# A change to a kernel

A Trainium2 kernel in raw Bass. Each change is traced through the code before it is run; then its result is given, and at the end why.

## The inputs

The reference program's inputs, by name, type and shape:

~~~text
x: float32 [8, 2048, 64]
adj: int32 [2048, 2048]
L0_gnn_W_w: float32 [64, 64]
L0_gnn_W_b: float32 [64]
L0_gnn_a: float32 [128, 2048]
L1_gnn_Wh: float32 [4, 64, 64]
L1_gnn_bh: float32 [4, 64]
L1_gnn_Wo: float32 [64, 256]
L1_gnn_bo: float32 [64]
L1_gnn_gamma: float32 [64]
L1_gnn_beta: float32 [64]
~~~

## The kernel

This version passes the check below. Parts that the changes do not touch are left out, as marked.

~~~python
from contextlib import ExitStack, contextmanager
import concourse.bass as bass
from concourse import mybir
ALU = mybir.AluOpType
ACT = mybir.ActivationFunctionType
AX = mybir.AxisListType
F32 = mybir.dt.float32
F16 = mybir.dt.float16
BF16 = mybir.dt.bfloat16
I32 = mybir.dt.int32
U32 = mybir.dt.uint32
P = 128
B, N, D = 8, 2048, 64
H = 4
NT = N // P
BD = B * D
BANK = 512
# ... lines 18 to 23 left out
G = 4
# ... lines 25 to 29 left out
def build(nc, x, adj, w0, b0, a, wh, bh, wo, bo, gamma, beta, out):
    ctx = ExitStack()
    with ctx:
        def sb(name, shape, dt):
            return ctx.enter_context(nc.sbuf_tensor(name, shape, dt))
# ... lines 35 to 37 left out
        def sem(name):
            if name not in made:
                made[name] = ctx.enter_context(nc.semaphore(name))
            return made[name]
# ... lines 42 to 44 left out
        mask = sb("mask", [P, NT * N], BF16)
        xs = sb("xs", [P, B * NT * D], F32)
        x_btc = xs[:, :].rearrange("p (b t c) -> p b t c", b=B, t=NT)
        ident = sb("ident", [P, P], F32)
        ident16 = sb("ident16", [P, P], BF16)
        off_diagonal = sb("off_diagonal", [P, P], BF16)
        ident_h = sb("ident_h", [P, P], F16)
        node_on = sb("node_on", [P, NT], F32)
        w0T2 = sb("w0T2", [P, P], F32)
        w16 = sb("w16", [P, 2, 2, H * D], F16)
        bh_rows = sb("bh_rows", [P, H, D], F32)
        rows = sb("rows", [P, 4, D], F32)
        hsum = sb("hsum", [P, BD], F32)
        s1 = sb("s1", [P, NT, B], F32)
        half_neg = sb("half_neg", [P, NT], F32)
        operands = sb("operands", [P, 3, 2, N], F16)
        hi_lo = operands[:, 0]
        lo_hi = operands[:, 1]
        bias = operands[:, 2].rearrange("p u n -> p (u n)").bitcast(F32).rearrange("p (i d) -> p i d", d=D)
        v_parts = sb("v_parts", [P, 2, NT * P], F16)
        scores = sb("scores", [P, 2, N], F32)
        probs = sb("probs", [P, 2, N], F32)
        probsT = sb("probsT", [P, 2, 2, 4, BANK], F16)
        probsT_hi, probsT_lo = probsT[:, 0], probsT[:, 1]
        low = sb("low", [P, 2, N], F16)
        outs = sb("outs", [P, 2, NT * D], F32)
        scratch = sb("scratch", [P, NT * D], F32)
        neg_max0 = sb("neg_max0", [P, 2], F32)
# ... lines 73 to 79 stand in the diff
        a_in = v_parts[:, :, :].rearrange("p u n -> p (u n)").bitcast(F32)
        work = probsT[:, 0].rearrange("p a k n -> p (a k n)").bitcast(F32).rearrange("p (k n) -> p k n", k=4)
        work2 = outs[:, :, :].rearrange("p u n -> p (u n)").rearrange("p (k n) -> p k n", k=4)
        h32 = low[:, :, :].rearrange("p u n -> p (u n)").bitcast(F32)
        aT = probsT[:, 1].rearrange("p a k n -> p (a k n)").bitcast(F32).rearrange("p (t f) -> p t f", t=NT)
        a_work = (work, h32.rearrange("p (k n) -> p k n", k=4))
# ... lines 86 to 92 stand in the diff
        shifted_max = sb("shifted_max", [P, 2], F32)
        ps = ctx.enter_context(nc.psum_tensor("ps", [P, 8, BANK], F32))
        block = ctx.enter_context(nc.Block())
        def pair(ap):
            return ap.rearrange("p (b c) -> p b c", c=D)
        def unrolled(eng, step, first, count, pause=None, whole=False):
            second = first == LAYER1
            def run(i, p, fresh=False):
# ... lines 101 to 108 left out
            last = first + count - 1
# ... lines 110 to 124 left out
        def strided(eng, first, end, by):
            with eng.Fori(first // by, end // by) as i:
                yield i * by
        def col(ap, i, w=1):
            return ap[:, i * w:(i + 1) * w] if isinstance(i, int) else ap[:, bass.ts(i, w)]
        def gate(eng, name):
            eng.sem_inc(sem(f"{name}_gate"), 1)
        def since(eng, s, n):
            if not (isinstance(n, int) and n <= 0):
                eng.wait_ge(s, n)
# ... lines 135 to 150 left out
        def h2_part(w, part):
            return h2_parts(w).rearrange("p (s k d) -> p s k d", s=G, k=2)[:, :, part, :]
# ... lines 153 to 162 left out
        def h_parts(w):
            return stage16(probs, w // 2, w % 2 * H * G * P, H * G * P)
        def hT_parts(w):
            return probsT[:, w // 2, w % 2].rearrange("p k n -> p (k n)")
        def banks16(bank, n):
            return ps[:, bank:bank + n, :].rearrange("p a n -> p (a n)").bitcast(F16)
        def within(k):
# ... lines 170 to 176 stand in the diff
            return (g - u) * 8 + 16
        def out_slot(tt):
            return ps[:, 6 + tt // 4 % 2, tt % 4 * D:(tt % 4 + 1) * D]
        def products(u):
            return ps[:, 2 + 2 * u:4 + 2 * u, :].rearrange("p a n -> p (a n)").rearrange("p (s h d) -> p s h d", s=G, h=H)
        def by_tiles(parts, part):
            return parts.rearrange("p (h s k d) -> p s h k d", h=H, s=G, k=2)[:, :, :, part, :]
# ... lines 184 to 189 left out
        def over_features(ap):
            return ap.rearrange("p (t o) -> p t o", o=1).to_broadcast([P, NT, D])
        def parameter(k):
            return rows[:, k:k + 1, :].to_broadcast([P, NT, D])
        def x1_of(b):
            return col(xs, b, NT * D)
        def y_of(b):
            return (hi_lo[:, 0].bitcast(F32), lo_hi[:, 0].bitcast(F32), v_parts[:, 0].bitcast(F32), operands[:, 2, 1].bitcast(F32),
                    hi_lo[:, 1].bitcast(F32), lo_hi[:, 1].bitcast(F32), outs[:, 0], outs[:, 1])[b]
# ... lines 199 to 202 left out
        def squares(b):
            return scores[:, 0, b % 2 * NT * D:(b % 2 + 1) * NT * D]
# ... lines 205 to 209 left out
        def group_bank(k):
            return ps[:, 6 + k % 2, 0:4 * D]
        def group_out(held, k):
            return outs[:, held, k * 4 * D:(k + 1) * 4 * D]
        def group_squares(k):
            return operands[:, 2, 0, k % 2 * 8 * D:(k % 2 + 1) * 8 * D].bitcast(F32)
        def over_four(ap):
            return ap.rearrange("p (t o) -> p t o", o=1).to_broadcast([P, 4, D])
        def once(eng, made, n):
            eng.wait_ge(sem(f"n_{made}"), n)
        @block.sync
        def _(sp):
            sp.dma_start(w_nat[0:D, 0:D], w0).then_inc(sem("weights_loaded"), 16)
            sp.dma_start(w_nat[:, D:3 * D].rearrange("p (k c) -> p k c", k=2),
                         wh.rearrange("(k h) d c -> (h d) k c", k=2)).then_inc(sem("weights_loaded"), 16)
            sp.dma_start(w_nat[0:D, 3 * D:7 * D], wo).then_inc(sem("weights_loaded"), 16)
# ... lines 226 to 252 stand in the diff
                             h_d[:, bass.ts(b, H), w * G * P:(w + 1) * G * P],
                             h_parts(w).rearrange("p (h n) -> p h n", h=H)).then_inc(sem(f"h_stored{w}"), 16)
            def store_hT(b, w):
                sp.wait_ge(sem("p1_hT_a"), b * 4 + w + 1)
                sp.wait_ge(sem("p1_hT_b"), b * 4 + w + 1)
                sp.dma_start((hT_d[b * H * P:(b + 1) * H * P, w * G * P:(w + 1) * G * P] if isinstance(b, int) else
                              hT_d[bass.ts(b, H * P), w * G * P:(w + 1) * G * P]).rearrange("(h q) n -> q h n", h=H),
# ... lines 260 to 266 left out
            def load_part(i, parity, k):
                s = sem(f"operands{parity}")
                if k == 3:
                    sp.dma_start(v_parts[:, parity, :], h_d[:, i, :] if isinstance(i, int) else h_d[:, bass.ds(i, 1), :]).then_inc(s, 16)
# ... lines 271 to 273 left out
                sp.dma_start(to[row:row + rows_, parity, :],
                             hT_d[at:at + rows_, :] if isinstance(i, int) else hT_d[bass.ds(at, rows_), :]).then_inc(s, 16)
# ... lines 276 to 286 left out
            def store_z(i, p, base=0):
                sp.wait_ge(sem("out_copied"), i * 4 + 4)
                gate(sp, "sp")
                sp.dma_start(z_d[:, i - base, :] if isinstance(i, int) else z_d[:, bass.ds(i - base, 1), :], outs[:, p, :]).then_inc(sem(f"z_stored{p}"), 16)
            def tile_step(g, i, t, p, back, second):
                u = t % 2
                for half in range(2):
                    if back(2):
                        sp.wait_ge(sem(f"low{half}"), g - 1)
                        gate(sp, "sp")
                        if half == 0:
                            since(sp, sem("weighed"), g - 3)
                            gate(sp, "sp")
                        w = slice(half * N // 2, (half + 1) * N // 2)
                        sp.dma_start_transpose(lowT[:, u, w].rearrange("p (c q) -> p c q", q=P), low[:, u, w]).then_inc(sem(f"low_turned{half}{u}"), 16)
# ... lines 302 to 319 left out
            def load_z(b, w):
                sp.dma_start(z_parts(w).bitcast(F32).rearrange("p (h n) -> p h n", h=H),
                             z_d[:, b * H:(b + 1) * H, w * G * D:(w + 1) * G * D] if isinstance(b, int) else
                             z_d[:, bass.ts(b, H), w * G * D:(w + 1) * G * D]).then_inc(sem(f"z_in{w}"), 16)
# ... lines 324 to 351 left out
            for u in range(2):
                for half in range(2):
                    sp.wait_ge(sem(f"low_turned{half}{u}"), turns(LAYER1 * NT - 2 + u, u))
# ... lines 355 to 371 left out
            unrolled(sp, tile_step, LAYER1, B)
            sp.wait_ge(sem("scores1"), INSTANCES * NT)
            for b in (4, 5):
                load_y(b)
            for b in (0, 1, 2, 3, 4, 5, 7, 6):
                once(sp, f"done{b}", 1)
                sp.dma_start(out[b].rearrange("(p t) c -> p (t c)", t=NT), x1_of(b)).then_inc(sem("out_stored"), 16)
# ... lines 379 to 384 stand in the diff
            pool.memset(w0T2[:, :], 0.0).then_inc(sem("w0T2_cleared"), 1)
            pool.memset(shifted[0:1, :], 0.0).then_inc(sem("shift_cleared"), 1)
            pool.wait_ge(sem("pool_const"), 3)
            pool.affine_select(out=ident[:, :], in_=ident[:, :], compare_op=ALU.not_equal, fill=1.0,
                               base=0, pattern=[[-1, P]], channel_multiplier=1).then_inc(sem("pool_const"), 1)
            pool.memset(node_on[0:1, 0:1], 0.0).then_inc(sem("pool_const"), 1)
            pool.wait_ge(sem("pool_const"), 5)
# ... lines 392 to 404 stand in the diff
                since(pool, sem("x1_done"), i - 1)
                pool.tensor_tensor(small[:, 3, w], small[:, 2, w], half_neg[:, 0:B], ALU.pow).then_inc(sem("a_rstd"), 1)
            pool.wait_ge(sem("x1_done"), NT)
            def part_step(k, u):
                since(pool, sem("p1_xT"), k - 1)
                gate(pool, "pool")
                x1 = col(xs, k, G * D).rearrange("p (s c) -> p s c", s=G)
                pool.tensor_copy(x_parts(u)[:, :, 0, :], x1).then_inc(sem("x1_hi"), 1)
                pool.wait_ge(sem("x1_hi"), k + 1)
                gate(pool, "pool")
                pool.tensor_tensor(x_parts(u)[:, :, 1, :], x1, x_parts(u)[:, :, 0, :], ALU.subtract).then_inc(sem("x1_lo"), 1)
            pool.tensor_copy(bias.rearrange("p (b h) d -> p b (h d)", h=H),
                             bh_rows[:, :, :].rearrange("p (o h) d -> p o (h d)", o=1).to_broadcast([P, B, H * D])).then_inc(sem("bias_made"), 1)
            def mask_step(t):
                m = col(mask, t, N)
                pool.tensor_scalar(m, m, -1.0, MASKED_SCORE, ALU.add, ALU.mult).then_inc(sem("mask_scaled"), 1)
                pool.wait_ge(sem("mask_scaled"), t + 1)
                gate(pool, "pool")
                d = mask[:, t * (N + P):t * (N + P) + P]
                pool.tensor_tensor(d, d, off_diagonal[:, :], ALU.mult).then_inc(sem("mask_ready"), 1)
# ... lines 425 to 428 left out
            def tile_step(g, i, t, p, back, second):
                u = 1 - t % 2
                if back(1):
                    pool.wait_ge(sem("exp_done"), g)
                    gate(pool, "pool")
                    for half in range(2):
                        if back(3):
                            pool.wait_ge(sem(f"low_turned{half}{u}"), turns(g - 3, u))
                            gate(pool, "pool")
                        w = slice(half * N // 2, (half + 1) * N // 2)
                        pool.tensor_tensor(low[:, u, w], probs[:, u, w], high[:, u, w], ALU.subtract).then_inc(sem(f"low{half}"), 1)
            unrolled(pool, tile_step, 0, LAYER1)
            with pool.Fori(0, B) as b:
                pool.tensor_tensor(by_tile(x1_of(b)), by_tile(x1_of(b)), parameter(3), ALU.add).then_inc(sem("beta_added"), 1)
            unrolled(pool, tile_step, LAYER1, B)
            def scale_y(b):
                if b < 6:
                    pool.wait_ge(sem(f"y_loaded{b}"), 16)
                once(pool, "root", 1 if b < 7 else 2)
                pool.tensor_tensor(by_tile(y_of(b)), by_tile(y_of(b)), over_features(ln_of(2, b)), ALU.mult).then_inc(sem("n_scaled"), 1)
            for b in range(B):
                scale_y(b)
        @block.tensor
        def _(pe):
# ... lines 453 to 523 stand in the diff
                for s in range(G):
                    last = pe.transpose(banks16(u, 1)[:, s * P:(s + 1) * P],
                                        x_parts(u).rearrange("p s k c -> p s (k c)")[:, s, :], ident_h[:, :])
                last.then_inc(sem("p1_xT"), 1)
            def turn_h(k, w):
                pe.wait_ge(sem("p1_lo"), k + 1)
                since(pe, sem("p1_hT_a"), k)
                since(pe, sem("p1_hT_b"), k)
                for c in range(H * G):
                    last = pe.transpose(banks16(6, 2)[:, c * P:(c + 1) * P], h_parts(w)[:, c * P:(c + 1) * P], ident_h[:, :])
                last.then_inc(sem("p1_hT"), 1)
            def p1_step(k, w, b):
                u = w % 2
                pe.wait_ge(sem("p1_xT_copied"), k + 1)
                since(pe, sem("p1_lo"), k - 1)
                for s in range(G):
                    o = ps[:, 2 + 2 * u + s // 2, (s % 2) * H * D:(s % 2 + 1) * H * D]
                    for part in range(2):
                        last = pe.matmul(o, xT_parts(u)[:, s * P:(s + 1) * P], w16[:, 0, part, :], start=(part == 0), stop=(part == 1))
                last.then_inc(sem("p1_h"), 1)
# ... lines 544 to 553 left out
            def tile_step(g, i, t, p, back, second):
# ... lines 555 to 557 left out
                if live and t == 0:
                    pe.wait_ge(sem(f"operands{p}"), (i - p) * (8 * OPERAND_DMAS) + 16 * OPERAND_DMAS)
# ... lines 560 to 567 left out
                for half in range(2):
                    if live:
                        since(pe, sem(f"masked{half}"), g)
# ... lines 571 to 574 left out
                        scored.then_inc(sem(f"scores{half}"), 1)
                    if turning:
                        if half == 0:
                            pe.wait_ge(sem("exp_done"), g - 1)
                        since(pe, sem(f"high_copied{half}"), g - 2)
# ... lines 580 to 582 left out
                        flipped.then_inc(sem(f"turned{half}"), 1)
                if back(3):
                    old, held, tt = back(3)
                    if tt % 4 == 0:
                        since(pe, sem("out_copied"), old * 4 + tt // 4 - 1)
# ... lines 588 to 595 left out
            def turn_z(k, w):
                u = w % 2
                pe.wait_ge(sem(f"z_in{w}"), (k - w) * 4 + 16)
                since(pe, sem("p2_zT_a"), k - 1)
                since(pe, sem("p2_zT_b"), k - 1)
                for c in range(H * G):
                    last = pe.transpose(banks16(2 * u, 2)[:, c * P:(c + 1) * P], z_parts(w)[:, c * P:(c + 1) * P], ident_h[:, :])
                last.then_inc(sem("p2_zT"), 1)
            def turn_h2(k, w):
                u = w % 2
                pe.wait_ge(sem("p2_lo"), k + 1)
                since(pe, sem("p2_hT"), k - 1)
                for s in range(G):
                    last = pe.transpose(banks16(6 + u, 1)[:, s * P:(s + 1) * P], h2_parts(w)[:, s * P:(s + 1) * P], ident_h[:, :])
                last.then_inc(sem("p2_turned"), 1)
            def p2_step(k, w, b):
# ... lines 612 to 616 left out
                since(pe, sem("p2_lo"), k - 1)
                for s in range(G):
                    for h in range(H):
                        for part in range(2):
                            last = pe.matmul(ps[:, 4 + u, s * D:(s + 1) * D], zT_parts(u)[:, (h * G + s) * P:(h * G + s + 1) * P],
                                             w16[:, 1, part, h * D:(h + 1) * D],
                                             start=(h == 0 and part == 0), stop=(h == H - 1 and part == 1))
                last.then_inc(sem("p2_h"), 1)
                if within(k - 1):
                    turn_h2(k - 1, (w + 3) % 4)
            turn_z(0, 0)
            quads(pe, p2_step)
            turn_h2(UNITS - 1, 3)
# ... lines 630 to 648 stand in the diff
                for b in range(B):
                    scaled = act.activation(x_btc[:, b, i, :], pair(centred(i))[:, b, :], ACT.Copy, scale=sm[:, 3, b:b + 1])
                scaled.then_inc(sem("x1_done"), 1)
            for i in range(NT):
                if i % 2 == 0 and i:
                    normalize(i - 2)
                    normalize(i - 1)
                act.wait_ge(sem("a_centred"), i + 1)
                since(act, sem("a_ssq"), i - 1)
# ... lines 658 to 660 left out
            def copy_xT(k, u):
                act.wait_ge(sem("p1_xT"), k + 1)
                since(act, sem("p1_h"), k - 1)
                act.copy(xT_parts(u), banks16(u, 1)[:, 0:G * P]).then_inc(sem("p1_xT_copied"), 1)
            def copy_hT(k, w):
                act.wait_ge(sem("p1_hT"), k + 1)
                since(act, sem(f"hT_stored{w}"), stores(k, w))
                act.copy(hT_parts(w)[:, 0:2 * G * P], banks16(6, 1)).then_inc(sem("p1_hT_a"), 1)
            def p1_step(k, w, b):
                u = w % 2
                act.wait_ge(sem("p1_h"), k + 1)
                since(act, sem("p1_hT"), k - 1)
                since(act, sem(f"h_stored{w}"), stores(k, w))
                act.copy(by_tiles(h_parts(w), 0), products(u)).then_inc(sem("p1_hi"), 1)
# ... lines 675 to 681 left out
            def tile_step(g, i, t, p, back, second):
                u = t % 2
                if back(1):
# ... lines 685 to 689 left out
                    since(act, sem("turned1"), g - 2)
                    since(act, sem("low1"), g - 2)
                    act.activation(probs[:, 1 - u, :], scores[:, 1 - u, :], ACT.Exp, bias=shifted_max[:, 1 - u:2 - u], scale=-1.0,
                                   accum_out=row_sum[:, held, tt:tt + 1]).then_inc(sem("exp_done"), 1)
                if group_at(back, 5, second) and not second:
                    old, held, k, n = group_at(back, 5, second)
                    act.wait_ge(sem("out_biased"), n)
                    act.activation(group_bank(k), group_tmp(k), ACT.Copy, scale=0.2).then_inc(sem("out_fifth"), 1)
                if group_at(back, 6, second) and not second:
                    old, held, k, n = group_at(back, 6, second)
                    act.wait_ge(sem("out_leaky"), n)
                    if k == 0:
                        since(act, sem(f"z_stored{held}"), (old - held) * 8)
                    act.copy(z_halves(held, k, 0), by_tile(group_bank(k))).then_inc(sem("out_high"), 1)
                if second and group_at(back, 5, second):
                    old, held, k, n = group_at(back, 5, second)
                    act.wait_ge(sem("n_biased"), n)
                    act.activation(group_bank(k), group_out(held, k), ACT.Copy, scale=0.2).then_inc(sem("n_fifth"), 1)
# ... lines 708 to 711 left out
                if back(2):
# ... lines 713 to 717 left out
                    since(act, sem("high_weighed"), g - 3)
                    act.wait_ge(sem("turned1"), g - 1)
                    act.copy(highT[:, u, N // 2:N], high_bank(1)).then_inc(sem("high_copied1"), 1)
            unrolled(act, tile_step, 0, LAYER1)
            def copy_zT(k, u):
                act.wait_ge(sem("p2_zT"), k + 1)
                since(act, sem("p2_h"), k - 1)
                act.copy(zT_parts(u)[:, 0:2 * G * P], banks16(2 * u, 1)).then_inc(sem("p2_zT_a"), 1)
            def p2_step(k, w, b):
# ... lines 727 to 730 left out
                since(act, sem("p2_turned"), k - 1)
                since(act, sem(f"h2_stored{w}"), (k - w) * 4)
                act.copy(h2_part(w, 0), ps[:, 4 + u, 0:G * D].rearrange("p (s d) -> p s d", s=G)).then_inc(sem("p2_hi"), 1)
# ... lines 734 to 741 left out
            def scale_x(b):
                once(act, "root2", b // 4 + 1)
                for t in range(NT):
                    w = slice(t * D, (t + 1) * D)
                    scaled = act.activation(x1_of(b)[:, w], sum_of(b)[:, w], ACT.Copy, scale=ln_of(5, b)[:, t:t + 1])
# ... lines 747 to 749 left out
            scale_x(0)
            square_x(5)
            scale_x(1)
            square_x(6)
            scale_x(2)
            square_x(7)
            scale_x(3)
# ... lines 757 to 764 stand in the diff
                dve.tensor_copy(w0T2[k * D:(k + 1) * D, k * D:(k + 1) * D], ps[0:D, 0, 0:D]).then_inc(sem("weights_copied"), 1)
            for k, wT in enumerate((ps[0:D, 0, D:D + H * D], ps[0:D, 1, 0:H * D])):
                for half in range(2):
                    w = slice(half * D, (half + 1) * D)
                    dve.tensor_copy(w16[w, k, 0, :], wT).then_inc(sem("w16_hi"), 1)
                dve.wait_ge(sem("w16_hi"), 2 * k + 2)
# ... lines 771 to 796 stand in the diff
                v, sm = i % 2, small[:, :, i % 2 * B:(i % 2 + 1) * B]
                dve.wait_ge(sem("a_squared"), i + 1)
                dve.tensor_reduce(sm[:, 2, :], pair(a_work[v][:, 3, :]), AX.X, ALU.add).then_inc(sem("a_ssq"), 1)
            def variance(i):
                sm = small[:, :, i % 2 * B:(i % 2 + 1) * B]
# ... lines 802 to 812 stand in the diff
                for i, w, sm in both:
                    dve.wait_ge(sem("s2_made"), i + 1)
                    dve.tensor_tensor(sm[:, 1, :], sm[:, 0, :], s1[:, i, :], ALU.add).then_inc(sem("s_sum"), 1)
                for i, w, sm in both:
                    dve.wait_ge(sem("s_sum"), i + 1)
                    dve.tensor_scalar(sm[:, 1, :], sm[:, 1, :], node_on[:, i:i + 1], None, ALU.mult).then_inc(sem("s_made"), 1)
                for i, w, sm in both:
                    dve.wait_ge(sem("s_made"), i + 1)
                    dve.tensor_tensor(pair(w[:, 0, :]), pair(hsum[:, :]), over(sm[:, 1, :]), ALU.mult).then_inc(sem("hp"), 1)
                if i0:
                    for i in (i0 - 2, i0 - 1):
                        spread(i)
                    for i in (i0 - 2, i0 - 1):
                        variance(i)
                for i, w, sm in both:
                    dve.wait_ge(sem("hp"), i + 1)
                    dve.scalar_tensor_tensor(w[:, 1, :], w[:, 0, :], 0.01, w[:, 0, :], ALU.mult, ALU.max).then_inc(sem("hp_leaky"), 1)
                for i, w, sm in both:
                    dve.wait_ge(sem("hp_leaky"), i + 1)
                    dve.tensor_tensor(pair(w[:, 1, :]), pair(w[:, 1, :]), x_btc[:, :, i, :], ALU.add).then_inc(sem("a_y"), 1)
                for i, w, sm in both:
                    dve.wait_ge(sem("a_y"), i + 1)
                    dve.tensor_reduce(sm[:, 0, :], pair(w[:, 1, :]), AX.X, ALU.add).then_inc(sem("a_mean"), 1)
                for i, w, sm in both:
                    dve.wait_ge(sem("a_mean"), i + 1)
                    since(dve, sem("x1_done"), i - 3)
                    dve.scalar_tensor_tensor(pair(centred(i)), over(sm[:, 0, :]), -1.0 / D, pair(w[:, 1, :]),
                                             ALU.mult, ALU.add).then_inc(sem("a_centred"), 1)
# ... lines 841 to 844 left out
            def copy_hT(k, w):
                dve.wait_ge(sem("p1_hT"), k + 1)
                since(dve, sem(f"hT_stored{w}"), stores(k, w))
                dve.tensor_copy(hT_parts(w)[:, 2 * G * P:4 * G * P], banks16(7, 1)).then_inc(sem("p1_hT_b"), 1)
            def p1_step(k, w, b):
                u = w % 2
                dve.wait_ge(sem("p1_hi"), k + 1)
                dve.tensor_tensor(by_tiles(h_parts(w), 1), products(u), by_tiles(h_parts(w), 0), ALU.subtract).then_inc(sem("p1_lo"), 1)
# ... lines 853 to 856 left out
            def tile_step(g, i, t, p, back, second):
                u = t % 2
                for c in range(2):
                    if t < NT:
                        dve.wait_ge(sem(f"scores{c}"), g + 1)
                        if c == 0:
                            since(dve, sem("exp_done"), g - 1)
# ... lines 864 to 871 left out
                if t < NT:
                    dve.wait_ge(sem("masked1"), g + 1)
                    dve.tensor_scalar(shifted_max[:, u:u + 1], neg_max[:, u:u + 1], LOG_SCALE, None, ALU.add).then_inc(sem("max_shifted"), 1)
                if back(2):
# ... lines 876 to 878 left out
                    since(dve, sem("high_weighed"), g - 3)
# ... lines 880 to 882 left out
                    dve.tensor_copy(highT[:, u, 0:N // 2], high_bank(0)).then_inc(sem("high_copied0"), 1)
# ... lines 884 to 887 left out
                if back(4) and back(4)[2] % 4 == 3:
# ... lines 889 to 892 left out
                    if k == 0 and second:
                        gate(dve, "dve")
                        since(dve, sem(f"z_stored{held}"), (old - held) * 8)
# ... lines 896 to 905 left out
            def split_z(back, second):
# ... lines 907 to 910 left out
                if group_at(back, 7, second):
                    old, held, k, n = group_at(back, 7, second)
                    dve.wait_ge(sem("out_high"), n)
                    dve.tensor_tensor(z_halves(held, k, 1), by_tile(group_bank(k)), z_halves(held, k, 0), ALU.subtract).then_inc(sem("out_copied"), 1)
            def normalize(back, second):
# ... lines 916 to 919 left out
                if group_at(back, 6, second):
# ... lines 921 to 923 left out
                    dve.tensor_reduce(total, by_tile(group_bank(k)), AX.X, ALU.add).then_inc(sem("n_sum"), 1)
                    dve.wait_ge(sem("n_sum"), n)
                    dve.scalar_tensor_tensor(by_tile(group_bank(k)), over_four(total), -1.0 / D, by_tile(group_bank(k)), ALU.mult, ALU.add).then_inc(sem("n_centred"), 1)
                if group_at(back, 7, second):
                    old, held, k, n = group_at(back, 7, second)
                    dve.wait_ge(sem("n_squared"), n)
                    dve.tensor_tensor(by_tile(group_out(held, k)), by_tile(group_bank(k)),
                                      rows[:, 2:3, :].to_broadcast([P, 4, D]), ALU.mult).then_inc(sem("out_copied"), 1)
                if group_at(back, 9, second):
# ... lines 933 to 936 left out
                    dve.tensor_reduce(ln[:, 1, first:first + 4] if isinstance(old, int) else ln[:, 1, bass.ds(first, 4)],
                                      by_tile(group_squares(k)), AX.X, ALU.add).then_inc(sem("n_ssq"), 1)
# ... lines 939 to 941 left out
            def copy_zT(k, u):
                dve.wait_ge(sem("p2_zT"), k + 1)
                since(dve, sem("p2_h"), k - 1)
                dve.tensor_copy(zT_parts(u)[:, 2 * G * P:4 * G * P], banks16(2 * u + 1, 1)).then_inc(sem("p2_zT_b"), 1)
            def copy_h2T(k, w):
                u = w % 2
                dve.wait_ge(sem("p2_turned"), k + 1)
                since(dve, sem(f"h2T_stored{w}"), (k - w) * 4)
                dve.tensor_copy(h2T_parts(w), banks16(6 + u, 1)[:, 0:G * P]).then_inc(sem("p2_hT"), 1)
            def p2_step(k, w, b):
# ... lines 952 to 955 left out
                dve.tensor_tensor(h2_part(w, 1), ps[:, 4 + u, 0:G * D].rearrange("p (s d) -> p s d", s=G), h2_part(w, 0),
                                  ALU.subtract).then_inc(sem("p2_lo"), 1)
# ... lines 958 to 962 left out
            def centre_x(b):
# ... lines 964 to 966 left out
                dve.tensor_tensor(x2, y_of(b), x1_of(b), ALU.add).then_inc(sem("n_added"), 1)
                once(dve, "added", b + 1)
                dve.tensor_reduce(ln_of(3, b), by_tile(x2), AX.X, ALU.add).then_inc(sem("n_sum2"), 1)
                once(dve, "sum2", b + 1)
                dve.scalar_tensor_tensor(by_tile(x2), over_features(ln_of(3, b)), -1.0 / D, by_tile(x2), ALU.mult, ALU.add).then_inc(sem("n_centred2"), 1)
            def spread_x(b):
                once(dve, "squared2", b + 1)
                dve.tensor_reduce(ln_of(4, b), by_tile(squares(b)), AX.X, ALU.add).then_inc(sem("n_ssq2"), 1)
# ... lines 975 to 994 left out
            def scale_x(b):
                once(dve, "root2", 2)
                dve.tensor_tensor(by_tile(x1_of(b)), by_tile(x1_of(b)), over_features(ln_of(5, b)), ALU.mult).then_inc(sem(f"n_done{b}"), 1)
# ... lines 998 to 1028 left out
~~~

## The check

Each version is built for the chip and then run in the instruction-level simulator with its race detector on. The run must end, and the outputs must be finite and agree with the reference within bounds. A version can fail by a data race, a semaphore race, a deadlock, NaN or inf, wrong values, a read of memory that it has not written, or a refusal by the build. The simulator fills memory that was never written with NaN and refuses most reads of bytes that still belong to an earlier tile.

## Change 1, to the kernel above

~~~diff
--- before.py
+++ after.py
@@ -73,7 +73,8 @@
         neg_max = sb("neg_max", [P, 2], F32)
         row_sum = sb("row_sum", [P, 2, NT], F32)
         row_inv = sb("row_inv", [P, 2, NT], F32)
-        adj_slot = scores[:, :, :].bitcast(I32)
+        adj_slots = (scores[:, 0, :].bitcast(I32), scores[:, 1, :].bitcast(I32),
+                     outs[:, :, :].rearrange("p u n -> p (u n)").bitcast(I32))
         h_hi = probs[:, :, :].rearrange("p u n -> p (u n)").bitcast(F16)
         h_lo = operands[:, 0:2].rearrange("p a u n -> p (a u n)")
         shifted = operands[:, 2, 0, 0:2 * BD]
@@ -86,7 +87,12 @@
         ln = scratch[:, 0:6 * B * NT].rearrange("p (k n) -> p k n", k=6)
         newton = scratch[:, 6 * B * NT:7 * B * NT]
         w_nat = scratch[:, 0:7 * D]
+        w0_twice = scratch[:, 7 * D:9 * D + 2]
+        x_sums = a_in[:, 0:4 * P].rearrange("p (g n) -> p g n", g=4)
         small = sb("small", [P, 4, NT], F32)
+        c12 = sb("c12", [P, NT, 2], F32)
+        shares = sb("shares", [P, NT], F32)
+        node_h = sb("node_h", [P, 2], F16)
         high = probs[:, :, :].rearrange("p u n -> p (u n)").bitcast(BF16).rearrange("p (u n w) -> p u n w", u=2, w=2)[:, :, :, 1]
         highT = probsT[:, 0].rearrange("p u k n -> p u (k n)").bitcast(BF16)
         lowT = probsT[:, 1].rearrange("p u k n -> p u (k n)")
@@ -170,7 +176,10 @@
             return not isinstance(k, int) or 0 <= k < UNITS
         def centred(i):
             return a_work[i % 2][:, 2, :] if i // 2 % 2 == 0 else work2[:, i % 2, :]
-        ones16 = operands[:, 2, 1, 0:P]
+        def adj_tile(k):
+            return (k + 1) % NT
+        def adjacent(t, i):
+            return mask[:, t * N + i * P:t * N + (i + 1) * P]
         def high_bank(half):
             return ps[:, 4 + half, :].bitcast(BF16)
         def turns(g, u):
@@ -226,27 +235,33 @@
             sp.dma_start(bh_rows[:, :, :].rearrange("p h d -> p (h d)"),
                          bh.rearrange("h d -> (h d)").rearrange("(o n) -> o n", o=1).to_broadcast([P, H * D])).then_inc(sem("weights_loaded"), 16)
             sp.dma_start(a_in, a).then_inc(sem("weights_loaded"), 16)
+            sp.wait_ge(sem("twice_cleared"), 1)
+            for k in range(2):
+                sp.dma_start(w0_twice[k * D:(k + 1) * D, k * D:(k + 1) * D], w0).then_inc(sem("weights_loaded"), 16)
+                sp.dma_start(w0_twice[k * D:(k + 1) * D, P + k:P + k + 1], b0.rearrange("(c o) -> c o", o=1)).then_inc(sem("weights_loaded"), 16)
             for k, row in enumerate((b0, bo, gamma, beta)):
                 sp.dma_start(rows[:, k, :], row.rearrange("(o c) -> o c", o=1).to_broadcast([P, D])).then_inc(sem("weights_loaded"), 16)
-            for half in range(2):
+            def load_x(half):
                 for b in range(B):
                     w = slice(half * NT // 2 * D, (half + 1) * NT // 2 * D)
                     sp.dma_start(x1_of(b)[:, w], x[b].rearrange("(p t) c -> p (t c)", t=NT)[:, w]).then_inc(sem(f"x_loaded{half}"), 16)
-            def load_adj(t, u):
-                sp.dma_start(adj_slot[:, u, :],
-                             adj.rearrange("(p t) m -> p (t m)", t=NT)[:, bass.ts(t, N)]).then_inc(sem(f"adj_loaded{u}"), 16)
-            load_adj(0, 0)
-            load_adj(1, 1)
-            with strided(sp, 2, NT, 2) as t:
-                for u in range(2):
-                    sp.wait_ge(sem("mask_made"), t + u - 1)
-                    load_adj(t + u, u)
-            sp.wait_ge(sem("lo_made"), NT)
-            sp.wait_ge(sem("shift_cleared"), 1)
-            sp.wait_ge(sem("hi_made"), NT)
-            for lo, hi in ((0, 112), (112, 127)):
-                sp.dma_start(shifted[lo + 1:hi + 1, 0:BD], h_hi[lo:hi, (NT - 1) * BD:NT * BD]).then_inc(sem("shifted_in"), 16)
-                sp.dma_start(shifted[lo + 1:hi + 1, BD:2 * BD], h_lo[lo:hi, (NT - 1) * BD:NT * BD]).then_inc(sem("shifted_in"), 16)
+            def load_adj(k):
+                t = adj_tile(k)
+                sp.dma_start(adj_slots[k % 3], adj.rearrange("(p t) m -> p (t m)", t=NT)[:, t * N:(t + 1) * N]).then_inc(sem(f"adj_loaded{k % 3}"), 16)
+            load_x(0)
+            for k in range(3):
+                load_adj(k)
+            load_x(1)
+            for k in range(3, NT):
+                sp.wait_ge(sem("mask_made"), k - 2)
+                load_adj(k)
+                if k == 12:
+                    sp.wait_ge(sem("lo_made"), NT)
+                    sp.wait_ge(sem("shift_cleared"), 1)
+                    sp.wait_ge(sem("hi_made"), NT)
+                    for lo, hi in ((0, 112), (112, 127)):
+                        sp.dma_start(shifted[lo + 1:hi + 1, 0:BD], h_hi[lo:hi, (NT - 1) * BD:NT * BD]).then_inc(sem("shifted_in"), 16)
+                        sp.dma_start(shifted[lo + 1:hi + 1, BD:2 * BD], h_lo[lo:hi, (NT - 1) * BD:NT * BD]).then_inc(sem("shifted_in"), 16)
             def store_h(b, w):
                 sp.wait_ge(sem("p1_lo"), b * 4 + w + 1)
                 sp.dma_start(h_d[:, b * H:(b + 1) * H, w * G * P:(w + 1) * G * P] if isinstance(b, int) else
@@ -379,6 +394,7 @@
             sp.wait_ge(sem("out_stored"), 16 * B)
         @block.gpsimd
         def _(pool):
+            pool.memset(w0_twice, 0.0).then_inc(sem("twice_cleared"), 1)
             pool.memset(ident[:, :], 0.0).then_inc(sem("pool_const"), 1)
             pool.memset(node_on[:, :], 1.0).then_inc(sem("pool_const"), 1)
             pool.memset(half_neg[:, :], -0.5).then_inc(sem("pool_const"), 1)
@@ -392,13 +408,22 @@
             pool.tensor_copy(ident16[:, :], ident[:, :]).then_inc(sem("pool_const"), 1)
             pool.tensor_copy(ident_h[:, :], ident[:, :]).then_inc(sem("pool_const"), 1)
             pool.tensor_scalar(off_diagonal[:, :], ident[:, :], -1.0, 1.0, ALU.mult, ALU.add).then_inc(sem("off_made"), 1)
-            for half in range(2):
-                pool.wait_ge(sem(f"x_loaded{half}"), 16 * B)
-                with strided(pool, half * NT // 2, (half + 1) * NT // 2, 2) as t:
-                    for u in range(2):
-                        pool.wait_ge(sem("xT"), t + u)
-                        gate(pool, "pool")
-                        pool.tensor_copy(pair(work[:, u, :]), x_btc[:, :, t + u, :]).then_inc(sem("x_staged"), 1)
+            pool.tensor_copy(node_h[:, :], node_on[:, 0:2]).then_inc(sem("node_made"), 1)
+            for k in range(NT):
+                pool.wait_ge(sem(f"x_loaded{k // 8}"), 16 * B)
+                pool.wait_ge(sem("hi_made"), k + 1)
+                remainder = pool.tensor_tensor(pair(col(h_lo, k, BD)), x_btc[:, :, k, :], pair(col(h_hi, k, BD)), ALU.subtract)
+                if k == 0:
+                    remainder.then_inc(sem("first_lo"), 1)
+                    pool.wait_ge(sem("first_lo"), 1)
+                    pool.memset(h_lo[0:1, 0:BD], 0.0).then_inc(sem("lo_made"), 1)
+                else:
+                    remainder.then_inc(sem("lo_made"), 1)
+            pool.wait_ge(sem("a_copied"), 4)
+            for k in range(NT):
+                since(pool, sem("s1_made"), k - 1)
+                pool.tensor_tensor(pair(work[:, k % 2, :]), x_btc[:, :, k, :], aT[:, k:k + 1, 0:D].to_broadcast([P, B, D]),
+                                   ALU.mult).then_inc(sem("s1_prod"), 1)
             for i in range(NT):
                 w = slice(i % 2 * B, (i % 2 + 1) * B)
                 pool.wait_ge(sem("a_var"), i + 1)
@@ -453,71 +478,69 @@
             pe.wait_ge(sem("pool_const"), 7)
             for _ in range(74):
                 pe.transpose(banks16(7, 1)[:, 0:P], ident_h[:, :], ident_h[:, :])
-            pe.wait_ge(sem("weights_loaded"), 16 * 9)
+            pe.wait_ge(sem("weights_loaded"), 16 * 13)
             pe.transpose(ps[0:D, 0, 0:D], w_nat[0:D, 0:D], ident[0:D, 0:D])
             for k in range(2):
                 pe.transpose(ps[0:D, 0, D + k * P:D + (k + 1) * P], w_nat[:, D + k * D:D + (k + 1) * D], ident[:, :])
             for k in range(H):
                 last = pe.transpose(ps[0:D, 1, k * D:(k + 1) * D], w_nat[0:D, 3 * D + k * D:3 * D + (k + 1) * D], ident[0:D, 0:D])
             last.then_inc(sem("weights_turned"), 1)
-            for q in range(4):
-                for j in range(4):
-                    last = pe.transpose(ps[:, 2 + q, j * P:(j + 1) * P],
-                                        a_in.rearrange("f (p t) -> f t p", t=NT)[:, 4 * q + j, :], ident[:, :])
-                last.then_inc(sem("a_turned"), 1)
+            for t in range(NT):
+                a_t = a_in.rearrange("f (p t) -> f t p", t=NT)[:, t, :]
+                pe.matmul(ps[:, 2 + t // 4, t % 4 * P:(t % 4 + 1) * P], a_t, w0_twice[:, 0:P], start=True, stop=True)
+                turned = pe.matmul(ps[:, 6, 2 * t:2 * t + 2], a_t, w0_twice[:, P:P + 2], start=True, stop=True)
+            turned.then_inc(sem("a_turned"), 1)
             pe.wait_ge(sem("weights_copied"), 2)
+            pe.wait_ge(sem("w16_lo"), 4)
             pe.wait_ge(sem("a_copied"), 4)
-            def make_h(t, u):
-                pe.wait_ge(sem("x_staged"), t + 1)
-                for k in range(4):
-                    last = pe.transpose(ps[:, 4 + u, k * P:(k + 1) * P], work[:, u, k * P:(k + 1) * P], ident[:, :])
-                last.then_inc(sem("xT"), 1)
-                pe.wait_ge(sem("xT_copied"), t + 1)
-                since(pe, sem("h32"), t)
-                for k in range(4):
-                    last = pe.matmul(ps[:, 6 + u, k * P:(k + 1) * P], work2[:, u, k * P:(k + 1) * P], w0T2[:, :], start=True, stop=True)
-                last.then_inc(sem("h_ready"), 1)
-            def products(sweep, u, t, hi, lo, start, stop):
-                for j in range(4):
-                    m = mask[:, t * N + sweep * (4 * P) + j * P:t * N + sweep * (4 * P) + (j + 1) * P] if isinstance(t, int) else \
-                        mask[:, bass.ds(t * N + (sweep * (4 * P) + j * P), P)]
-                    pe.matmul(ps[:, 4 * u + j, :], m, hi, start=start, stop=False)
-                    last = pe.matmul(ps[:, 4 * u + j, :], m, lo, start=False, stop=stop)
+            pe.wait_ge(sem("c_copied"), 1)
+            pe.wait_ge(sem("degree_cleared"), 1)
+            pe.wait_ge(sem("node_made"), 1)
+            def neighbours(bank, t, i, hi, lo, start, stop):
+                pe.matmul(ps[:, bank, :], adjacent(t, i), hi, start=start, stop=False)
+                return pe.matmul(ps[:, bank, :], adjacent(t, i), lo, start=False, stop=stop)
+            def degree(t, stop):
+                for i in range(NT):
+                    pe.matmul(ps[:, 7, i:i + 1], adjacent(t, i), node_h[:, 0:1] if t < 2 else node_h[:, 1:2], start=False, stop=stop)
+            def sum_x(k, stop):
+                for g in range(4):
+                    for part in (h_hi, h_lo):
+                        last = pe.matmul(ps[:, 7, NT + g:NT + g + 1], part[:, k * BD + g * P:k * BD + (g + 1) * P], node_h[:, 1:2],
+                                         start=False, stop=stop)
                 return last
-            def products_of(sweep, u, t, start):
-                pe.wait_ge(sem("mask_made"), t + 1)
-                if sweep == 0:
-                    pe.wait_ge(sem("lo_made"), t)
-                products(sweep, u, t, col(h_hi, t - 1, BD), col(h_lo, t - 1, BD), start, False)
-            def products_shifted(sweep, u, start):
-                return products(sweep, u, 0, shifted[:, 0:BD], shifted[:, BD:2 * BD], start, True)
-            make_h(0, 0)
-            make_h(1, 1)
-            for t in range(2, NT):
-                make_h(t, t % 2)
-                products_of(0, 0, t - 1, t == 2)
-            products_of(0, 0, NT - 1, False)
+            for k in range(NT - 1):
+                pe.wait_ge(sem("mask_made"), k + 1)
+                pe.wait_ge(sem("hi_made"), k + 1)
+                pe.wait_ge(sem("lo_made"), k + 1)
+                for i in range(7):
+                    neighbours(i, adj_tile(k), i, col(h_hi, k, BD), col(h_lo, k, BD), k == 0, False)
+                degree(adj_tile(k), False)
+                sum_x(k, False)
+            pe.wait_ge(sem("mask_made"), NT)
             pe.wait_ge(sem("hi_made"), NT)
             pe.wait_ge(sem("lo_made"), NT)
-            pe.wait_ge(sem("ones_made"), 1)
-            for t in range(NT):
-                pe.matmul(ps[:, 4, :], ones16, h_hi[:, t * BD:(t + 1) * BD], start=(t == 0), stop=False)
-                last = pe.matmul(ps[:, 4, :], ones16, h_lo[:, t * BD:(t + 1) * BD], start=False, stop=(t == NT - 1))
+            degree(0, True)
+            sum_x(NT - 1, True).then_inc(sem("degree_ready"), 1)
+            pe.wait_ge(sem("shifted_in"), 16 * 4)
+            for i in range(4):
+                last = neighbours(i, 0, i, shifted[:, 0:BD], shifted[:, BD:2 * BD], False, True)
+            last.then_inc(sem("neigh_ready"), 1)
+            pe.wait_ge(sem("share_product"), 1)
+            pe.wait_ge(sem("x_sums_made"), 1)
+            for g in range(4):
+                last = pe.matmul(ps[:, 7, g * P:(g + 1) * P], x_sums[:, g, :], w0T2[:, :], start=True, stop=True)
             last.then_inc(sem("hsum_ready"), 1)
-            pe.wait_ge(sem("shifted_in"), 16 * 4)
-            products_shifted(0, 0, False).then_inc(sem("neigh_ready"), 1)
-            pe.wait_ge(sem("hsum_copied"), 1)
-            for i in range(4, NT):
-                bank = ps[:, i % 8, :]
-                if i >= 8:
+            for i in range(4, 7):
+                last = neighbours(i, 0, i, shifted[:, 0:BD], shifted[:, BD:2 * BD], False, True)
+            last.then_inc(sem("neigh_ready"), 1)
+            for i in range(7, NT):
+                if i == 7:
+                    pe.wait_ge(sem("hsum_copied"), 1)
+                else:
                     pe.wait_ge(sem("neigh_free"), i - 7)
-                for t in range(1, NT):
-                    m = mask[:, t * N + i * P:t * N + (i + 1) * P]
-                    pe.matmul(bank, m, col(h_hi, t - 1, BD), start=(t == 1), stop=False)
-                    pe.matmul(bank, m, col(h_lo, t - 1, BD), start=False, stop=False)
-                m = mask[:, i * P:(i + 1) * P]
-                pe.matmul(bank, m, shifted[:, 0:BD], start=False, stop=False)
-                pe.matmul(bank, m, shifted[:, BD:2 * BD], start=False, stop=True).then_inc(sem("neigh_ready"), 1)
+                for k in range(NT - 1):
+                    neighbours(i % 8, adj_tile(k), i, col(h_hi, k, BD), col(h_lo, k, BD), k == 0, False)
+                neighbours(i % 8, 0, i, shifted[:, 0:BD], shifted[:, BD:2 * BD], False, True).then_inc(sem("neigh_ready"), 1)
             def turn_x1(k, u):
                 since(pe, sem("x1_lo"), k + 1)
                 since(pe, sem("p1_xT_copied"), k - 1)
@@ -630,19 +653,17 @@
             unrolled(pe, tile_step, LAYER1, B, whole=True)
         @block.scalar
         def _(act):
-            act.wait_ge(sem("a_turned"), 4)
+            act.wait_ge(sem("pool_const"), 7)
+            def high_x(half):
+                act.wait_ge(sem(f"x_loaded{half}"), 16 * B)
+                for k in range(half * 8, half * 8 + 8):
+                    act.activation(pair(col(h_hi, k, BD)), x_btc[:, :, k, :], ACT.Copy, scale=node_on[:, k:k + 1]).then_inc(sem("hi_made"), 1)
+            act.wait_ge(sem("a_turned"), 1)
             for q in range(4):
                 act.copy(aT[:, 4 * q:4 * q + 4, :], ps[:, 2 + q, :].rearrange("p (j n) -> p j n", j=4)).then_inc(sem("a_copied"), 1)
-            with strided(act, 0, NT, 2) as t:
-                for u in range(2):
-                    act.wait_ge(sem("xT"), t + u + 1)
-                    act.wait_ge(sem("h_ready"), t + u)
-                    act.copy(work2[:, u, :], ps[:, 4 + u, :]).then_inc(sem("xT_copied"), 1)
-                    act.wait_ge(sem("h32"), t + u + 1)
-                    act.activation(h_hi[:, bass.ts(t + u, BD)], h32[:, u * BD:(u + 1) * BD], ACT.Copy,
-                                   scale=node_on[:, bass.ds(t + u, 1)]).then_inc(sem("hi_made"), 1)
-            act.wait_ge(sem("hsum_ready"), 1)
-            act.copy(hsum[:, :], ps[:, 4, :]).then_inc(sem("hsum_copied"), 1)
+            act.copy(c12[:, :, :], ps[:, 6, 0:2 * NT].rearrange("p (t k) -> p t k", k=2)).then_inc(sem("c_copied"), 1)
+            high_x(0)
+            high_x(1)
             def normalize(i):
                 sm = small[:, :, i % 2 * B:(i % 2 + 1) * B]
                 act.wait_ge(sem("a_rstd"), i + 1)
@@ -757,8 +778,8 @@
             scale_x(6)
         @block.vector
         def _(dve):
-            dve.wait_ge(sem("weights_loaded"), 16 * 9)
-            dve.memset(ones16, 1.0).then_inc(sem("ones_made"), 1)
+            dve.memset(ps[:, 7, 0:NT + 4], 0.0).then_inc(sem("degree_cleared"), 1)
+            dve.wait_ge(sem("weights_loaded"), 16 * 13)
             dve.wait_ge(sem("weights_turned"), 1)
             dve.wait_ge(sem("w0T2_cleared"), 1)
             for k in range(2):
@@ -771,26 +792,25 @@
                 for half in range(2):
                     w = slice(half * D, (half + 1) * D)
                     dve.tensor_tensor(w16[w, k, 1, :], wT, w16[0:D, k, 0, :], ALU.subtract).then_inc(sem("w16_lo"), 1)
-            dve.wait_ge(sem("a_copied"), 4)
             b0_all = rows[:, 0:1, :].to_broadcast([P, B, D])
-            with strided(dve, 0, NT, 2) as t:
-                for u in range(2):
-                    dve.wait_ge(sem("h_ready"), t + u + 1)
-                    hv = pair(h32[:, u * BD:(u + 1) * BD])
-                    dve.tensor_tensor(hv, pair(ps[:, 6 + u, :]), b0_all, ALU.add).then_inc(sem("h32"), 1)
-                    dve.wait_ge(sem("h32"), t + u + 1)
-                    prod = pair(h32[:, 2 * BD:3 * BD])
-                    dve.tensor_tensor(prod, hv, aT[:, bass.ds(t + u, 1), 0:D].to_broadcast([P, B, D]), ALU.mult).then_inc(sem("s1_prod"), 1)
-                    dve.wait_ge(sem("s1_prod"), t + u + 1)
-                    dve.tensor_reduce(s1[:, t + u, :], prod, AX.X, ALU.add).then_inc(sem("s1_made"), 1)
-                    dve.wait_ge(sem("s1_made"), t + u + 1)
-                    dve.wait_ge(sem("hi_made"), t + u + 1)
-                    dve.scalar_tensor_tensor(h_lo[:, bass.ts(t + u, BD)], h32[:, u * BD:(u + 1) * BD], node_on[:, bass.ds(t + u, 1)],
-                                             h_hi[:, bass.ts(t + u, BD)], ALU.mult, ALU.subtract).then_inc(sem("lo_made"), 1)
-                    dve.wait_ge(sem(f"adj_loaded{u}"), t * 8 + 16)
-                    dve.tensor_scalar(mask[:, bass.ts(t + u, N)].rearrange("p (t q) -> p t q", t=NT),
-                                      adj_slot[:, u, :].rearrange("p (q t) -> p t q", t=NT), 0.0, None, ALU.is_gt).then_inc(sem("mask_made"), 1)
-            dve.wait_ge(sem("hsum_copied"), 1)
+            for k in range(NT):
+                dve.wait_ge(sem(f"adj_loaded{k % 3}"), k // 3 * 16 + 16)
+                dve.tensor_scalar(col(mask, adj_tile(k), N).rearrange("p (t q) -> p t q", t=NT),
+                                  adj_slots[k % 3].rearrange("p (q t) -> p t q", t=NT), 0.0, None, ALU.is_gt).then_inc(sem("mask_made"), 1)
+                if k >= 8:
+                    for j in (2 * k - 16, 2 * k - 15):
+                        dve.wait_ge(sem("s1_prod"), j + 1)
+                        dve.tensor_reduce(s1[:, j, :], pair(work[:, j % 2, :]), AX.X, ALU.add).then_inc(sem("s1_made"), 1)
+            dve.wait_ge(sem("degree_ready"), 1)
+            dve.wait_ge(sem("c_copied"), 1)
+            dve.tensor_copy(x_sums, ps[:, 7, NT:NT + 4].rearrange("p (g o) -> p g o", o=1).to_broadcast([P, 4, P])).then_inc(sem("x_sums_made"), 1)
+            dve.tensor_tensor(shares[:, :], ps[:, 7, 0:NT], c12[:, :, 1], ALU.mult).then_inc(sem("share_product"), 1)
+            dve.wait_ge(sem("share_product"), 1)
+            dve.tensor_tensor(shares[:, :], shares[:, :], c12[:, :, 0], ALU.add).then_inc(sem("shares_made"), 1)
+            dve.wait_ge(sem("shares_made"), 1)
+            dve.wait_ge(sem("s1_made"), NT)
+            dve.tensor_tensor(s1[:, :, :], s1[:, :, :], shares[:, :].rearrange("p (t o) -> p t o", o=1).to_broadcast([P, NT, B]),
+                              ALU.add).then_inc(sem("s1_made"), 1)
             def over(ap):
                 return ap.rearrange("p (b o) -> p b o", o=1).to_broadcast([P, B, D])
             def spread(i):
@@ -802,11 +822,17 @@
                 dve.wait_ge(sem("a_ssq"), i + 1)
                 dve.tensor_scalar(sm[:, 2, :], sm[:, 2, :], 1.0 / D, EPS, ALU.mult, ALU.add).then_inc(sem("a_var"), 1)
             for i0 in range(0, NT, 2):
-                dve.wait_ge(sem("neigh_ready"), max(1, i0 - 1))
+                dve.wait_ge(sem("neigh_ready"), 1 if i0 < 3 else max(2, i0 - 3))
                 both = [(i, a_work[i % 2], small[:, :, i % 2 * B:(i % 2 + 1) * B]) for i in (i0, i0 + 1)]
                 for i, w, sm in both:
                     dve.tensor_tensor(pair(w[:, 0, :]), pair(ps[:, i % 8, :]), aT[:, i:i + 1, D:P].to_broadcast([P, B, D]),
                                       ALU.mult).then_inc(sem("neigh_free"), 1)
+                if i0 == 0:
+                    dve.wait_ge(sem("hsum_ready"), 1)
+                    dve.scalar_tensor_tensor(pair(hsum[:, :]), b0_all, float(N - 1), pair(ps[:, 7, :]),
+                                             ALU.mult, ALU.add).then_inc(sem("hsum_copied"), 1)
+                    dve.wait_ge(sem("s1_made"), NT + 1)
+                    dve.wait_ge(sem("hsum_copied"), 1)
                 for i, w, sm in both:
                     dve.wait_ge(sem("neigh_free"), i + 1)
                     dve.tensor_reduce(sm[:, 0, :], pair(w[:, 0, :]), AX.X, ALU.add).then_inc(sem("s2_made"), 1)
~~~

### Trace

1. The diff, hunk by hunk.
- Buffers: `adj_slot` becomes three `adj_slots` (two over `scores`, one over `outs`). `w0_twice` (in `scratch`), `x_sums` (over `a_in`), `c12`, `shares` and `node_h` are new.
- Helpers: `adj_tile` and `adjacent` are added; `ones16` goes.
- SP: four more weight DMAs behind `twice_cleared`, loads through three slots, shifted rows sent after load 12.
- Pool: clears `w0_twice`, makes `node_h`, then `h_lo` as the remainder of x, then the s1 products.
- PE: `a` times `w0_twice` into banks 2-5 and 6; neighbour sums of x for i 0-6 in banks 0-6, later ones in bank i % 8; degrees and x sums in bank 7 columns 0:20 with `start=False`; hsum in bank 7.
- ACT: copies `c12`, makes `h_hi` from x.
- DVE: clears bank 7 columns 0:20, makes masks, reduces s1, makes shares and hsum, and waits for the new `neigh_ready` counts.

2. Weights count. The old value was 9 (three `w_nat`, one `bh`, one `a`, four rows). Two trips of two DMAs add 4, giving 13, matching `16 * 13` on PE and DVE. `w0_twice` is columns 448:578 of a 1024-column `scratch`, beyond `w_nat` (0:448). Its zeros precede the block DMAs by `sp.wait_ge(sem("twice_cleared"), 1)`.

3. Slots. Load k=3 reuses slot 0 after `mask_made >= 1`, which is mask 0. Load 15 waits for 13, which is mask 12, also slot 0. DVE waits `k // 3 * 16 + 16`: 16 for k=0, 48 for k=8, 96 for k=15. One load per slot semaphore is in flight, because the next is issued only after the mask that awaited the previous one. Closed.

4. Does SP's stop at k=12 lock anything? It needs `lo_made` 16 and `hi_made` 16. These need both x halves, loaded earlier, and `a_turned`, which needs no mask. DVE at k=8 waits for `s1_prod`, which Pool makes after all remainders and `a_copied`. Neither needs load 13. There is no cycle.

5. Is `work` safe? Pool writes half k%2 after `s1_made >= k-1`, which covers product k-2. DVE reduces j after `s1_prod >= j+1`; for k=8 that is j=0,1 and for k=15 j=14,15. The later DVE writes come after `s1_made >= NT`. `aT` occupies the other half of `probsT`. Closed.

6. Arithmetic. `a_t` times `w0_twice` yields both halves of `a` folded through w0, and columns 128:130 give the two dot products with b0. With `shares` = degree times c2 plus c1, the sum s2 + s1 is complete. hsum is W times the x sum plus `float(N - 1)` times b0, with node (0,0) zeroed by `node_on` and by the memset of `h_lo[0:1, 0:BD]`. Tile 1 pairs with k=0 and tile 0 with the shifted rows, and both use `node_h[:, 0:1]`. Consistent.

7. Banks 0-6. Bank 0 and 1 readers finish by `w16_lo >= 4` and `weights_copied >= 2`; banks 2-5 by `a_copied >= 4`; bank 6 by `c_copied >= 1`. All are waited for before `neighbours`. For i=8, `neigh_free >= 1` frees bank 0. `neigh_ready` is 1 for i 0-3, 2 for 4-6 and i-4 after that. DVE's `max(2, i0 - 3)` at i0=6 gives 3, which covers i=7; at i0=14 it gives 11, which covers i=15. Closed.

8. Bank 7, late part. DVE reads columns 0:20 after `degree_ready`. PE overwrites with hsum only after `share_product` and `x_sums_made`. PE's i=7 waits for `hsum_copied`. `x_sums` overlays `a_in`, whose PE reads finished before `a_turned`, which ACT's `c_copied` follows and DVE waits on. Closed.

9. Bank 7, early part. The first DVE instruction is `dve.memset(ps[:, 7, 0:NT + 4], 0.0).then_inc(sem("degree_cleared"), 1)`, with no wait in front. PE begins with `pe.wait_ge(sem("pool_const"), 7)` and then `for _ in range(74): pe.transpose(banks16(7, 1)[:, 0:P], ident_h[:, :], ident_h[:, :])`. Those are 128 fp16 slots, bytes 0-255 of bank 7. The memset covers bytes 0-79 on the same 128 partitions. Does anything order the two writers?

10. Pool's seven increments are three memsets, the affine select, the `node_on` memset and two copies (`ident16`, `ident_h`). Pool waits only on `pool_const` itself up to there, so no DVE completion passes to PE. PE waits for `degree_cleared` only after the transposes, the weight transposes and the `a` matmuls. In the other direction, DVE's memset precedes even its `weights_loaded` wait. Neither order is enforced.

11. Before the change, DVE's first memset went to `ones16` in SBUF, and warm-up bank 7 had only PE writers until later. The conflict is therefore new. The Trainium skill's page on PSUM says an engine write in the same bank and quadrant as a TensorE write at the same moment is a collision, with colliding writes mostly dropped; guarding is by semaphore.

12. Would values also fail? If the memset lands first, the transposes put identity over the zeros. By the same page a 2-byte transpose clears the bank's bits, so the first `start=False` matmul in each column would overwrite and later ones add. The sums would then come out right. The likely run is thus numerically sound, and the fault is the missing order itself.

13. Remaining operands: `hsum` has one PSUM input, `b0_all` being in SBUF; Pool touches no PSUM; the new SBUF growth is under 300 bytes a partition. Nothing is found there.

14. Forecast: the unordered writes of DVE's memset and PE's warm-up transposes into bytes 0-79 of bank 7 should be reported as a data race early in the run. The doubt is whether the detector needs the two to overlap in time, since the memset probably ends long before `pool_const` reaches 7.

Verdict before the run: it fails with a data race (chance of passing: 15 in 100).

### Result

The version failed with a data race.

~~~text
PsumBankConflict: PSUM bank conflict (core 0): PE WRITE(ps) and the earlier DVE WRITE(ps) both use PSUM bank 7, partitions 0-31, and nothing orders them: the earlier instruction is DVE instruction #1 and engine PE is only synchronized with DVE instructions through #0.
Prior Instruction I-20060 : DVE Memset out=[dt.float32@ps_set+3584:[[4096, 128], [1, 20]]] mode=Const constant=0  update:S[degree_cleared]++1
Current Instruction I-4676 :  PE Matmult wait:S[pool_const]>=7 out=[dt.float16@ps_set+7168:[[8192, 128], [1, 128]]] in=[dt.float16@ident_h_set:[[128, 128], [1, 128]], dt.float16@ident_h_set:[[128, 128], [1, 128]]] start_tensor_calc=True stop_tensor_calc=True is_transpose=True tile_size=(128, 128) tile_position=(0, 0) 
~~~

## Trying a fix

Steps 9 and 10 found this. DVE instruction #1 is the memset that updates `degree_cleared`, and the PE instruction is a warm-up transpose whose only wait is `pool_const` >= 7, so PE knows DVE through #0. This repair orders the two; putting the memset behind `weights_turned` also leaves its zeros last.

~~~diff
--- before.py
+++ after.py
@@ -779,7 +779,7 @@
         @block.vector
         def _(dve):
-            dve.memset(ps[:, 7, 0:NT + 4], 0.0).then_inc(sem("degree_cleared"), 1)
             dve.wait_ge(sem("weights_loaded"), 16 * 13)
             dve.wait_ge(sem("weights_turned"), 1)
+            dve.memset(ps[:, 7, 0:NT + 4], 0.0).then_inc(sem("degree_cleared"), 1)
             dve.wait_ge(sem("w0T2_cleared"), 1)
             for k in range(2):
~~~

PE raises `weights_turned` on a transpose issued after all 74 warm-up transposes, and it waits for `degree_cleared` before the first degree matmul, so both sides of the memset are ordered. Between them PE writes only banks 0 to 6. No cycle arises, since PE reaches `weights_turned` without DVE. Zeros suit either state of the written-bits. The remaining risk is a second fault that the early stop hid, in the new sums or the reused buffers. Chance of passing: 82 in 100.

The patched version stopped with an error in the simulator.

~~~text
RuntimeError: I-4813: start=False matmul into ps outside an open accumulation group in that PSUM bank (none started, already stopped, or the data belongs to another group): missing start=True?
~~~

### A second try, on top of the first

The first fault is gone: no bank conflict is reported, and another one that it hid now shows. The message says that a `start=False` matmul found no open accumulation group in its bank. Instructions recounted from the first warm-up transpose, likely I-4676, with one number per wait, put I-4813 at the first matmul of `degree`, after the 14 `neighbours` matmuls of k=0, whose first ones start their groups. In bank 7 the change wrote zeros by `dve.memset` and gave every `degree` and `sum_x` matmul `start=False`. An engine write opens no group. A start per column would clear the other columns' written-bits. One PE product of zeros over columns 0:20 must open the group. The last k has a related slip: `degree(0, True)` stops column by column before `sum_x`, whose hi product stops before its lo. One closing product cures both.

~~~diff
--- before.py
+++ after.py
@@ -495,5 +495,7 @@
             pe.wait_ge(sem("a_copied"), 4)
             pe.wait_ge(sem("c_copied"), 1)
-            pe.wait_ge(sem("degree_cleared"), 1)
+            def add_zeros(start, stop):
+                return pe.matmul(ps[:, 7, 0:NT + 4], ident_h[0:D, :], ident_h[0:D, D:D + NT + 4], start=start, stop=stop)
+            add_zeros(True, False)
             pe.wait_ge(sem("node_made"), 1)
             def neighbours(bank, t, i, hi, lo, start, stop):
@@ -520,6 +522,7 @@
             pe.wait_ge(sem("hi_made"), NT)
             pe.wait_ge(sem("lo_made"), NT)
-            degree(0, True)
-            sum_x(NT - 1, True).then_inc(sem("degree_ready"), 1)
+            degree(0, False)
+            sum_x(NT - 1, False)
+            add_zeros(False, True).then_inc(sem("degree_ready"), 1)
             pe.wait_ge(sem("shifted_in"), 16 * 4)
             for i in range(4):
@@ -781,5 +784,4 @@
             dve.wait_ge(sem("weights_loaded"), 16 * 13)
             dve.wait_ge(sem("weights_turned"), 1)
-            dve.memset(ps[:, 7, 0:NT + 4], 0.0).then_inc(sem("degree_cleared"), 1)
             dve.wait_ge(sem("w0T2_cleared"), 1)
             for k in range(2):
~~~

Rows 0:64 and columns 64:84 of `ident_h` are zero and ready since `pool_const` 7, so the opening product writes exact zeros and sets the bits of all 20 columns, and the closing one changes no sum. Bank 7 then has only PE writers until DVE reads after `degree_ready`. The memset and its semaphore go together, leaving no stray wait. The risk is how the simulator matches narrow columns to a wider group, or a later hidden fault. Chance of passing: 80 in 100.

The patched version passed the check.

The run confirms that the opener, the closer and the dropped memset pass together; none was tried alone, and the patch was not run on a chip. It removes the race, since bank 7's early writers are now all PE, and it gives the simulator the open group that it asked for. By the PSUM page `last_mm` has no effect on the chip, so the early stops named as a slip would change no sum there; whether the simulator would refuse them is not run. It gives up only the memset. "One PE product of zeros over columns 0:20 must open the group" is too strong: by the PSUM page, `start=True` on only the first `degree` matmul would clear the bits, and later columns would overwrite.

## Why change 1 failed

The first rule comes from the message: two engines' writes to one PSUM bank and partitions need an order, whatever the distance in time. The PSUM page asks for semaphores by bank and quadrant, and for reads as well as writes. Before the change, DVE's first memset went to `ones16` in SBUF, so the warm-up shared bank 7 with no early DVE write.

The second rule comes from the second run: the simulator takes a `start=False` matmul, called as these are, only inside an accumulation group that a matmul has opened in that bank. An engine's zeros do not open one. On trn2 the PSUM page allows zeros with no `first_mm`, since adding to zero and overwriting agree, so this refusal shows no wrong sum on a chip.

On a chip, overlapping accesses raise `PSUM_COLLISION`. Whether this short memset would overlap a warm-up that waits for seven Pool instructions is not run, so harm there is unsettled.

The trace in hindsight. Steps 9 and 10 decided the first result, and both hold: the memset has no wait in front, and the seven Pool increments carry no DVE completion to PE. The byte counts also hold: 20 float32 columns end at byte 79, 128 fp16 slots at byte 255. The result settles step 14's doubt: the checker asks only whether "nothing orders them". Step 12's claim that the sums would come out right rests on the PSUM page and is not run. The trace named no second fault: step 12 weighed the bits of the first `start=False` matmul but not whether the simulator accepts it with no group open. The patched version starts and stops that group on PE.

To carry over. When a change adds a read or write by one engine to a PSUM bank, list every use of that bank on the same partitions by other engines, warm-up transposes included, and find semaphores that order each one before or after it. For the simulator, also check that a `start=True` matmul opens the group which the `start=False` matmuls join; an engine's zeros do not.
